# A change to a kernel

A Trainium2 kernel in raw Bass. Each change is traced through the code before it is run; then its result is given, and at the end why.

## The inputs

From the reference program:

~~~python
kernel_name = 'mk_perceiver_d1_seqx_r8_dd0bd0'
~~~

The reference program's inputs, by name, type and shape:

~~~text
x: float32 [32, 64, 128]
ctx_512: float32 [32, 1601, 64]
L0_xattn_ln1_g: float32 [128]
L0_xattn_ln1_b: float32 [128]
L0_xattn_ln2_g: float32 [128]
L0_xattn_ln2_b: float32 [128]
L0_xattn_a1_wq: float32 [16, 128, 32]
L0_xattn_a1_wk: float32 [16, 128, 32]
L0_xattn_a1_wv: float32 [16, 128, 32]
L0_xattn_a1_li1_w: float32 [512, 128]
L0_xattn_a1_li1_b: float32 [128]
L0_xattn_a1_lnx_g: float32 [128]
L0_xattn_a1_lnx_b: float32 [128]
L0_xattn_a1_lny_g: float32 [128]
L0_xattn_a1_lny_b: float32 [128]
L0_xattn_a1_ln3_g: float32 [128]
L0_xattn_a1_ln3_b: float32 [128]
L0_xattn_a1_li2_w: float32 [128, 512]
L0_xattn_a1_li2_b: float32 [512]
L0_xattn_a1_li3_w: float32 [512, 128]
L0_xattn_a1_li3_b: float32 [128]
L0_xattn_a2_wq: float32 [16, 128, 32]
L0_xattn_a2_wk: float32 [16, 64, 32]
L0_xattn_a2_wv: float32 [16, 64, 32]
L0_xattn_a2_li1_w: float32 [512, 128]
L0_xattn_a2_li1_b: float32 [128]
L0_xattn_a2_lnx_g: float32 [128]
L0_xattn_a2_lnx_b: float32 [128]
L0_xattn_a2_lny_g: float32 [64]
L0_xattn_a2_lny_b: float32 [64]
L0_xattn_a2_ln3_g: float32 [128]
L0_xattn_a2_ln3_b: float32 [128]
L0_xattn_a2_li2_w: float32 [128, 512]
L0_xattn_a2_li2_b: float32 [512]
L0_xattn_a2_li3_w: float32 [512, 128]
L0_xattn_a2_li3_b: float32 [128]
L0_attn_Wq: float32 [128, 128]
L0_attn_bq: float32 [128]
L0_attn_Wk1: float32 [128, 128]
L0_attn_bk1: float32 [128]
L0_attn_Wv: float32 [128, 128]
L0_attn_bv: float32 [128]
L0_attn_Wk2: float32 [128, 128]
L0_attn_bk2: float32 [128]
L0_attn_Wp: float32 [128, 128]
L0_attn_bp: float32 [128]
L0_ffn_shared_w1: float32 [256, 128]
L0_ffn_shared_w2: float32 [128, 256]
L0_ffn_expert_w1: float32 [8, 256, 128]
L0_ffn_expert_w2: float32 [8, 128, 256]
L0_ffn_router_w: float32 [8, 128]
L0_ffn_ln_gamma: float32 [128]
L0_ffn_ln_beta: float32 [128]
~~~

## The kernel

This version passes the check below. Parts that the changes do not touch are left out, as marked.

~~~python
from contextlib import ExitStack
import concourse.bass as bass
from concourse import mybir
F32 = mybir.dt.float32
F16 = mybir.dt.float16
ALU = mybir.AluOpType
ACT = mybir.ActivationFunctionType
AX = mybir.AxisListType
P = 128
B, S, C = 32, 64, 128
T, CY = 1601, 64
H, D = 16, 32
TOK = B * S
GROUPS = 4
GB = B // GROUPS
GT = GB * S // P
GN = GB * S
FF = 4 * C
FT = FF // P
HL, DL = 16, 8
NE, FE = 8, 256
NX = NE + 1
EPS = 1e-5
MAGIC_MIN_SCALE = 1e-5
SCORE_SCALE = float(D) ** -0.5
QUERY_SCALE = 0.125
TJ = (T + P - 1) // P
TLAST = T - (TJ - 1) * P
HB = 4
HS = H * S
EARLY = B - GB
class Chain:
    def __init__(self, eng, sem, base):
        self.eng, self.sem, self.base, self.n = eng, sem, base, 0
    def __call__(self, ins):
        self.n += 1
        ins.then_inc(self.sem, 1)
        self.eng.wait_ge(self.sem, self.base + self.n)
def spread(ap, shape):
    return ap.unsqueeze(len(ap.shape)).broadcast_to(shape)
def perceiver_kernel(nc, a, out):
    with ExitStack() as whole:
        def sb(name, shape, dt=F32, scope=whole):
            return scope.enter_context(nc.sbuf_tensor(name, shape, dt))
        ps = whole.enter_context(nc.psum_tensor("banks", [P, 8, 512], F32))
        w = {}
        w["ident"] = sb("ident", [P, P])
        w["ident16"] = sb("ident16", [P, P], F16)
        w["minus_half"] = sb("minus_half", [P, 16])
# ... lines 50 to 56 left out
        rows = ["xattn_ln1_g", "xattn_ln1_b", "xattn_ln2_g", "xattn_ln2_b", "xattn_a1_li1_b", "xattn_a1_li3_b",
                "xattn_a2_li1_b", "xattn_a2_li3_b", "attn_bp"]
# ... lines 59 to 68 left out
        w["before"] = sb("before", [P, P])
# ... lines 70 to 80 left out
        w["context"] = Context(nc, a, w, lambda n, s: sb("context_" + n, s),
                               lambda n: whole.enter_context(nc.semaphore("x_" + n)))
        w["ahead"] = Ahead(nc, w, ps, lambda n, s, d=F32: sb("ahead_" + n, s, d),
                           lambda n: whole.enter_context(nc.semaphore("o_" + n)))
# ... lines 85 to 96 left out
        w["inverse"] = Inverse(nc, w, lambda n, s: sb("inverse_" + n, s), lambda n: whole.enter_context(nc.semaphore("i_" + n)))
# ... lines 98 to 101 left out
def prepare_weights(nc, a, w, ps, sb):
    with ExitStack() as ctx:
        sem = lambda n: ctx.enter_context(nc.semaphore("p_" + n))
# ... lines 105 to 113 left out
        NT = TOK // P
# ... lines 115 to 118 left out
        var = sb("var", [P, 2, NT])
        rstd = sb("rstd", [P, 2, NT])
        var_ready, rstd_ready, x_normed = sem("var_ready"), sem("rstd_ready"), sem("x_normed")
# ... lines 122 to 124 left out
        pool_steps = sem("pool_steps")
# ... lines 126 to 136 left out
        SPREADS = [(0, 0), (0, 1), (1, 0), (0, 2), (1, 1), (0, 3), (1, 2), (1, 3)]
        spread_n = lambda k, q: SPREADS.index((k, q)) + 1
        tiles = lambda q: range(GT * q, GT * q + GT)
        def wait_taken(eng, n):
            of_dve = sum(by_vector[:n + 1])
            if of_dve:
                eng.wait_ge(by_dve, of_dve)
            eng.wait_ge(by_act, n + 1 - of_dve)
        with nc.Block() as block:
# ... lines 146 to 212 left out
            def _(pool):
                step = Chain(pool, pool_steps, 0)
                def blocks(name):
                    return w[name][:, :].rearrange("p (b j) -> p b j", b=2)
                def keep(name, op, base, pattern, mult, fill=0.0, ap=None):
                    v = blocks(name) if ap is None else ap
                    step(pool.affine_select(out=v, in_=v, compare_op=op, fill=fill, base=base, pattern=pattern,
                                            channel_multiplier=mult))
                def power(k, q):
                    cols = slice(GT * q, GT * q + GT)
                    pool.wait_ge(var_ready, spread_n(k, q))
                    pool.tensor_tensor(rstd[:, k, cols], var[:, k, cols], w["minus_half"][:, 0:GT], ALU.pow).then_inc(rstd_ready, 1)
                key_rows = w["keys"][:, :, :, :, :].rearrange("p q b r t -> p (q b r t)")
                value_rows = w["values"][:, :, :, :, :].rearrange("p b k j d -> p (b k j d)")
# ... lines 227 to 254 left out
            def _(dve):
                step = Chain(dve, dve_steps, 0)
                four = lambda t, q: t[:, GT * q:GT * q + GT, :]
                def moments(k, q, src):
                    for i in tiles(q):
                        nc.vector.bn_stats(stats[:, i, :], src[:, i, :])
                    dve.drain()
                    for i in tiles(q):
                        last = nc.vector.bn_aggr(mv[:, i, :], stats[:, i, :])
                    step(last)
                    cols = slice(GT * q, GT * q + GT)
                    scale, shift = (1.0 + EPS, EPS * EPS) if k == 0 else (1.0, EPS)
                    nc.vector.tensor_scalar(var[:, k, cols], mv[:, cols, 1], scale, shift, ALU.mult, ALU.add).then_inc(var_ready, 1)
                def first(q):
                    dve.wait_ge(x_in[q], 16)
                    moments(0, q, x)
                def apply(k, q, src):
                    dve.wait_ge(rstd_ready, spread_n(k, q))
                    for i in tiles(q):
                        last = nc.vector.tensor_scalar(n0[:, i, :], src[:, i, :], mv[:, i, 0:1], rstd[:, k, i:i + 1], ALU.subtract, ALU.mult)
                    return last
                def second(q):
                    step(apply(0, q, x))
                    if q == 0:
                        dve.wait_ge(ln1_in, 32)
                    step(nc.vector.tensor_tensor(four(n0, q), four(n0, q), wide_row(w, "L0_xattn_ln1_g"), ALU.mult))
                    step(nc.vector.tensor_tensor(four(w["x3"], q), four(n0, q), wide_row(w, "L0_xattn_ln1_b"), ALU.add))
                    moments(1, q, w["x3"])
                def third(q):
                    apply(1, q, w["x3"]).then_inc(x_normed, 1)
# ... lines 285 to 321 left out
            def _(pe):
                pe.wait_ge(attn_in, attn_n[0])
                pe.wait_ge(pool_steps, 2)
                ident = w["ident"]
                for n, (kind, k) in enumerate(items):
# ... lines 327 to 364 left out
class Norms:
    def __init__(self, nc, sb, var_ready, rstd_ready, per, tag, tiles=GT):
        self.nc, self.per, self.var_ready, self.rstd_ready, self.tiles = nc, per, var_ready, rstd_ready, tiles
        self.stats = sb("stats_" + tag, [P, tiles, 6])
        self.mv = sb("mv_" + tag, [P, tiles, 2])
        self.var = sb("var_" + tag, [P, tiles])
        self.rstd = sb("rstd_" + tag, [P, tiles])
    def moments(self, dve, step, src, twice=False):
        nc = self.nc
        for i in range(self.tiles):
            last = nc.vector.bn_stats(self.stats[:, i, :], src[:, i, :])
        dve.drain()
        for i in range(self.tiles):
            last = nc.vector.bn_aggr(self.mv[:, i, :], self.stats[:, i, :])
        step(last)
        scale, shift = (1.0 + EPS, EPS * EPS) if twice else (1.0, EPS)
        nc.vector.tensor_scalar(self.var[:, :], self.mv[:, :, 1], scale, shift, ALU.mult, ALU.add).then_inc(self.var_ready, 1)
    def apply(self, dve, g, k, dst, src):
        dve.wait_ge(self.rstd_ready, g * self.per + (k + 1))
        for i in range(self.tiles):
            last = self.nc.vector.tensor_scalar(dst[:, i, :], src[:, i, :], self.mv[:, i, 0:1], self.rstd[:, i:i + 1],
                                                ALU.subtract, ALU.mult)
        return last
    def on_vector(self, dve, step, g, k, dst, src):
        self.moments(dve, step, src)
        return self.apply(dve, g, k, dst, src)
    def on_pool(self, pool, g, k, minus_half):
        pool.wait_ge(self.var_ready, g * self.per + (k + 1))
        pool.tensor_tensor(self.rstd[:, :], self.var[:, :], minus_half[:, 0:self.tiles], ALU.pow).then_inc(self.rstd_ready, 1)
def wide_row(w, name, tiles=GT):
    i = w["row_of"][name]
    return w["row"][:, i:i + 1, :].broadcast_to([P, tiles, C])
def latent_self_attention(nc, a, w, ps, sb):
    with ExitStack() as ctx:
        sem = lambda n: ctx.enter_context(nc.semaphore("s_" + n))
# ... lines 400 to 402 left out
        xnT = sb("xnT", [P, GN])
# ... lines 404 to 416 left out
        var_ready, rstd_ready = sem("var_ready"), sem("rstd_ready")
        xy_ready = sem("xy_ready")
        items_filled, items_by_act, items_by_dve = sem("items_filled"), sem("items_by_act"), sem("items_by_dve")
        scored, shifted, exped, normed, masked = (sem("scored"), sem("shifted"), sem("exped"), sem("normed"), sem("masked"))
# ... lines 421 to 427 left out
        NORMS = 3
        norms = Norms(nc, sb, var_ready, rstd_ready, NORMS, "s")
        pairs = GT
        QUERY, KEY, VALUE, ITEMS = 0, 4, 8, 12
        TURN, SUMS = 7, 6
        HID = 4
        vec = lambda n: w["vec"][:, w["vec_of"]["L0_xattn_" + n]:w["vec_of"]["L0_xattn_" + n] + 1]
        ON_PE = """turn3 scores0 scores1 hid0 hid1 scores2 scores3 hid2 hid3 mlp turn_probs0 item0 sums0 turn_probs1 item1
                   sums1 out0 turn_probs2 item2 sums2 out1 turn_probs3 item3 sums3 out2 out3 item4 turnq item5 item6 item7
                   item8 item9 item10 item11"""
        ON_ACT = """turn3 exp0 exp1 hid0 hid1 hid2 hid3 exp2 features probs0 exp3 item0 att0 probs1 item1 att1 probs2 item2
                    att2 probs3 item3 att3 item4 turnq item5 item6 item7 item8 item9 item10 item11"""
        ON_DVE = """resid shift0 shift1 normalise0 shift2 normalise1 shift3 take4 normalise2 normalise3 moments4 item0 item1 apply4
                    item2 item3 moments5 apply5 start moments3 item4 item5 item6 apply3 item7 item8 item9 item10 item11"""
        ON_POOL = "mask0 mask1 mask2 mask3 power4 keep4 power5 power3"
        BEFORE = ("turn3", "hid", "mlp", "resid", "take4", "moments4", "apply4", "keep4", "moments5", "apply5", "turnq", "power4", "power5")
        NEXT = ("item", "features")
        def stages(order, kinds):
            named = []
            for word in order.split():
                name = word if word in BEFORE or word in ("moments3", "apply3", "power3") else word.rstrip("0123456789")
                kind = "before" if name in BEFORE else "next" if name in NEXT else "this"
                if kind in kinds:
                    named.append((name, int(word[len(name):] or 0)))
            return named
        LAST_ON_PE = """turn3 scores0 scores1 hid0 hid1 scores2 scores3 hid2 hid3 mlp turn_probs0 query0 sums0 turn_probs1 query1 sums1
                        out0 turn_probs2 query2 sums2 out1 turn_probs3 query3 sums3 out2 out3 turned0 turned1 turnq"""
        LAST_ON_ACT = """turn3 exp0 exp1 hid0 hid1 hid2 hid3 exp2 probs0 exp3 query0 att0 probs1 query1 att1 probs2 query2
                         att2 probs3 query3 att3 turned0 turned1 turnq"""
        LAST_ON_DVE = """resid shift0 shift1 normalise0 shift2 normalise1 shift3 take4 normalise2 normalise3 means0 query0 moments4 query1
                         apply4 query2 moments5 query3 variances0 apply5 start means1 moments3 turned0 turned1 variances1 long0 apply3"""
        LAST_ON_POOL = "mask0 mask1 clear mask2 mask3 power4 centre0 keep4 power5 scale0 split0 centre1 power3"
        END_ON_PE = """long0 long1 long2 turn3 long3 hid0 hid1 long4 hid2 long5 hid3 long6 long7 mlp next0 next1
                       short0 short2 short4 short6 rest0 rest1 rows turnq"""
        END_ON_ACT = "turn3 hid0 hid1 hid2 hid3 long0 long1 long2 long3 long4 long5 long6 long7 next0 next1 turnq"
        END_ON_DVE = """long1 resid long2 long3 long4 long5 long6 long7 take4 moments4 next0 next1 short0 short2 apply4 short4 moments5
                        short6 rest0 rest1 rows apply5"""
        END_ON_POOL = "scale1 split1 power4 keep4 power5"
        AHEAD = ("query", "turned", "long", "next", "short", "rest", "rows")
        ahead = w["ahead"]
        def named(order):
            for word in order.split():
                name = word if word in BEFORE or word in ("moments3", "apply3", "power3") else word.rstrip("0123456789")
                yield name, int(word[len(name):] or 0)
        def item_of(stage, p):
            return ("turn" if stage == "turned" else stage), p
        def passes(engine, order, walk, last, end):
            walk(stages(" ".join(w for w in order.split() if w.startswith("item")), ("next",)), -1)
            walk(stages(order, ("this", "next")), 0)
            with engine.Fori(0, GROUPS - 2) as g:
                walk(stages(order, ("before", "this", "next")), g + 1)
            walk(named(last), GROUPS - 1)
            walk(named(end), GROUPS)
        assert GT == 4
        def item_parts(n):
            bank = n % 4
            if n < KEY:
                return [[(queries[S * h:S * h + S, n, :], ps[S * h:S * h + S, bank, :])] for h in range(2)]
            if n < VALUE:
                block = lambda r: (keys[D * r:D * r + D, n - KEY, :, r, :], ps[D * r:D * r + D, bank, :].rearrange("p (b t) -> p b t", b=GB))
                return [[block(0), block(1)], [block(2), block(3)]]
            rows = lambda j: slice(S * j, S * j + S)
            m = 2 * (n - VALUE)
            return [[(values[rows(j), m + u, :, j, :], ps[rows(j), bank, 256 * u:256 * u + 256].rearrange("p (k d) -> p k d", d=D)) for u in range(2)]
                    for j in range(2)]
        context = w["context"]
        with nc.Block() as block:
            @block.sync
            def _(sp):
                for x in range(2):
                    context.load(sp, x, x)
                ahead.place_max(sp, 0, 0)
            @block.gpsimd
            def _(pool):
                def walk(order, x):
                    for stage, p in order:
                        if stage == "mask":
                            pool.wait_ge(normed, x * pairs + (p + 1))
                            pool.tensor_tensor(prob[:, p, :, :], prob[:, p, :, :],
                                               w["later"][:, :].unsqueeze(1).broadcast_to([P, H, S]), ALU.mult).then_inc(masked, 1)
                        elif stage == "power3":
                            norms.on_pool(pool, x, 0, w["minus_half"])
                        elif stage == "clear":
                            pool.wait_ge(scored, GROUPS * pairs)
                            pool.wait_ge(masked, x * pairs + 2)
                            context.clear(pool)
                        elif stage == "centre":
                            context.centre(pool, p, p)
                        elif stage == "scale":
                            context.scale(pool, p, p)
                        elif stage == "split":
                            context.split(pool, p, p)
                        elif stage == "keep4":
                            pool.wait_ge(x3_ready, x)
                            pool.tensor_copy(w["x3"][:, bass.ds((x - 1) * GT, GT), :], x3[:, :, :]).then_inc(x3_kept, 1)
                        else:
                            norms.on_pool(pool, x - 1, 1 if stage == "power4" else 2, w["minus_half"])
                pool.sem_inc(x3_kept, 1)
                passes(pool, ON_POOL, walk, LAST_ON_POOL, END_ON_POOL)
            @block.vector
            def _(dve):
                tt = nc.vector.tensor_tensor
                four = lambda b: ps[:, b, :].rearrange("p (i c) -> p i c", i=GT)
                THIS, LATE = 14, 4
                def walk(order, x):
# ... lines 533 to 535 left out
                    for stage, p in order:
                        if stage == "shift":
                            dve.wait_ge(scored, x * pairs + (p + 1))
                            sc = ps[:, 2 * (p % 2):2 * (p % 2) + 2, :].rearrange("p k (h t) -> p (k h) t", t=S)
                            step(nc.vector.tensor_reduce(mx[:, p % 2, :], sc, AX.X, ALU.max))
                            tt(prob[:, p, :, :], sc, spread(mx[:, p % 2, :], [P, H, S]), ALU.subtract).then_inc(shifted, 1)
                        elif stage == "normalise":
                            dve.wait_ge(exped, x * pairs + (p + 1))
                            step(nc.vector.tensor_reduce(den[:, p % 2, :], prob[:, p, :, :], AX.X, ALU.add))
                            step(nc.vector.reciprocal(rden[:, p % 2, :], den[:, p % 2, :]))
# ... lines 546 to 553 left out
                        elif stage == "moments3":
                            dve.wait_ge(started, x + 1)
                            dve.wait_ge(attended_pair, x * pairs + pairs)
                            step(tt(xo[:, :, :], xo[:, :, :], four(SUMS), ALU.add))
                            norms.moments(dve, step, xo)
# ... lines 559 to 593 left out
            def _(act):
                act.sem_inc(q_taken, 1)
                def features(x):
                    src = w["xqT"][:, bass.ds(x * GN, GN)]
                    act.activation(xnT[:, :], src, ACT.Identity, scale=vec("a1_lnx_g"), bias=vec("a1_lnx_b")).then_inc(xy_ready, 1)
                    act.activation(ynT[:, :], src, ACT.Identity, scale=vec("a1_lny_g"), bias=vec("a1_lny_b")).then_inc(xy_ready, 1)
                def walk(order, x):
                    for stage, p in order:
                        if stage == "exp":
                            act.wait_ge(shifted, x * pairs + (p + 1))
                            act.activation(prob[:, p, :, :], prob[:, p, :, :], ACT.Exp, scale=SCORE_SCALE).then_inc(exped, 1)
                        elif stage == "probs":
                            act.wait_ge(probs_turned, x * pairs + (p + 1))
                            if p >= 2:
                                act.wait_ge(summed, x * pairs + (p - 1))
                            act.copy(probT[:, p % 2, :, :], ps[:, HID:HID + 2, :].rearrange("p k (h s) -> p (k h) s", s=P)).then_inc(probT_ready, 1)
                        elif stage == "att":
                            act.wait_ge(summed, x * pairs + (p + 1))
                            if p >= 2:
                                act.wait_ge(attended_pair, x * pairs + (p - 1))
                            act.copy(att[:, p % 2, :, :], ps[:, TURN, :].rearrange("p (k s) -> p k s", s=P)).then_inc(att_ready, 1)
                        elif stage == "features":
                            act.wait_ge(items_filled, (x + 1) * ITEMS)
                            features(x + 1)
                        elif stage == "item":
                            act.wait_ge(items_filled, (x + 1) * ITEMS + (p + 1))
                            for dst, src in item_parts(p)[0]:
                                last = act.copy(dst, src)
                            last.then_inc(items_by_act, 1)
                        elif stage == "turn3":
                            act.wait_ge(n3_turned, x)
                            act.activation(h3T[:, :], ps[:, TURN, :], ACT.Identity, scale=vec("a1_ln3_g"), bias=vec("a1_ln3_b")).then_inc(h3_ready, 1)
                        elif stage == "hid":
                            act.wait_ge(hid_filled, (x - 1) * FT + (p + 1))
                            act.activation(hid[:, p, :], ps[:, HID + p % 2, :], ACT.Gelu, bias=w["li2_b"]["a1"][:, p:p + 1]).then_inc(hid_ready, 1)
                        elif stage == "turnq":
                            act.wait_ge(q_turned, x)
                            act.activation(w["xqT"][:, bass.ds((x - 1) * GN, GN)], ps[:, TURN, :], ACT.Identity, scale=vec("a2_lnx_g"),
                                           bias=vec("a2_lnx_b")).then_inc(q_taken, 1)
                        elif stage in AHEAD:
                            ahead.raise_to_act(act, *item_of(stage, p))
                features(0)
                passes(act, ON_ACT, walk, LAST_ON_ACT, END_ON_ACT)
                act.wait_ge(q_taken, GROUPS + 1)
            @block.tensor
            def _(pe):
                ident = w["ident"]
                def turn(src, done):
                    for i in range(GT):
                        last = nc.tensor.transpose(ps[:, TURN, P * i:P * i + P], src[:, i, :], ident[:, :])
                    last.then_inc(done, 1)
                def walk(order, x):
                    y = x - 1
                    for stage, p in order:
                        if stage == "item":
                            if p == 0:
                                pe.wait_ge(xy_ready, (x + 1) * 2 + 2)
                                if not (isinstance(x, int) and x < 0):
                                    pe.wait_ge(shifted, x * pairs + pairs)
                            if p >= 4:
                                pe.wait_ge(items_by_act, (x + 1) * ITEMS + (p - 3))
# ... lines 655 to 665 left out
                        elif stage == "scores":
# ... lines 667 to 669 left out
                            else:
                                pe.wait_ge(shifted, x * pairs + (p - 1))
                            for q in range(H // 4):
                                for u in range(2):
# ... lines 674 to 678 left out
                        elif stage == "turn_probs":
                            pe.wait_ge(masked, x * pairs + (p + 1))
                            if p >= 1:
                                pe.wait_ge(probT_ready, x * pairs + p)
                            flat = prob[:, p, :, :].rearrange("p (k j) t -> p k (j t)", j=2)
                            for k in range(H // 2):
                                last = nc.tensor.transpose(ps[:, HID + k // 4, P * (k % 4):P * (k % 4) + P], flat[:, k, :], ident[:, :])
                            last.then_inc(probs_turned, 1)
                        elif stage == "sums":
                            pe.wait_ge(probT_ready, x * pairs + (p + 1))
                            if p >= 1:
                                pe.wait_ge(att_ready, x * pairs + p)
                            for k in range(H // 2):
                                for u in range(2):
# ... lines 693 to 696 left out
                        elif stage == "out":
                            pe.wait_ge(att_ready, x * pairs + (p + 1))
                            if p == 0 and not (isinstance(x, int) and x == 0):
                                pe.wait_ge(mlp_taken, x)
# ... lines 701 to 721 left out
                        elif stage == "turnq":
                            pe.wait_ge(q_normed, x)
                            if not (isinstance(x, int) and x == GROUPS):
                                pe.wait_ge(att_ready, x * pairs + pairs)
                            turn(n0, q_turned)
                        elif stage in AHEAD:
                            if (stage, p) == ("query", 0):
                                pe.wait_ge(shifted, GROUPS * pairs)
                            ahead.put(pe, *item_of(stage, p))
                passes(pe, ON_PE, walk, LAST_ON_PE, END_ON_PE)
class Inverse:
    def __init__(self, nc, w, sb, sem):
        self.nc, self.w = nc, w
        flat = w["keys"][:, :, :, :, :].rearrange("p q b r t -> p (q b r t)")
        self.spread = flat[:, 8 * TJ * CY + HS:8 * TJ * CY + HS + 512]
        self.den = sb("den", [P, 2, 512 // P])
        self.out = nc.dram_tensor("inverse_rows", (B, 2, 512), F32, kind="Internal").ap()
        self.den_in, self.den_inv, self.inv_in, self.spread_in, self.scaled = (
            sem("den_in"), sem("den_inv"), sem("inv_in"), sem("spread_in"), sem("scaled"))
    def row(self, x, half):
        return self.w["attended"][CY * half:CY * half + 1, x, :]
    def fetch(self, sp, x):
        if x:
            sp.wait_ge(self.inv_in, 32 * x)
        for half in range(2):
            sp.dma_start(self.den[:, half, :], self.row(x, half)).then_inc(self.den_in, 16)
    def invert(self, dve, x):
        dve.wait_ge(self.den_in, 32 * x + 32)
        self.nc.vector.reciprocal(self.den[:, :, :], self.den[:, :, :]).then_inc(self.den_inv, 1)
    def hand_out(self, sp, x):
        sp.wait_ge(self.den_inv, x + 1)
        for half in range(2):
            sp.dma_start(self.out[x, half, :].rearrange("(p c) -> p c", p=P), self.den[:, half, :]).then_inc(self.inv_in, 16)
        sp.wait_ge(self.inv_in, 32 * x + 32)
        if x:
            sp.wait_ge(self.scaled, x)
        for half in range(2):
            sp.dma_start(self.spread[CY * half:CY * half + CY, :], self.out[x, half, :].partition_broadcast(CY)).then_inc(self.spread_in, 16)
    def scale(self, pool, x):
        pool.wait_ge(self.spread_in, 32 * x + 32)
        att = self.w["attended"][:, x, :]
        pool.tensor_tensor(att, att, self.spread, ALU.mult).then_inc(self.scaled, 1)
class Context:
# ... lines 765 to 779 left out
        self.var = sb("var", [P, TJ])
        self.rstd = sb("rstd", [P, TJ])
        self.raw_in = [sem(f"raw_in{k}") for k in range(2)]
        self.raw_free, self.mean_ready, self.squares_ready, self.var_ready = (
            sem("raw_free"), sem("mean_ready"), sem("squares_ready"), sem("var_ready"))
        self.pool_steps, self.ctx_ready, self.parts_ready, self.parts_turned = (
            sem("pool_steps"), sem("ctx_ready"), sem("parts_ready"), sem("parts_turned"))
        self.dve_steps, self.high_ready = sem("dve_steps"), sem("high_ready")
    def load(self, sp, x, slot):
        sp.wait_ge(self.raw_free, x + 1)
        src = self.a["ctx_512"][bass.ds(x, 1), :, :].rearrange("o t c -> (o t) c")
        sp.dma_start(self.raw[:, slot % 2, 0:TJ - 1, :], src[0:P * (TJ - 1), :].rearrange("(p j) c -> p j c", j=TJ - 1)).then_inc(self.raw_in[slot % 2], 16)
        sp.dma_start(self.raw[0:TLAST, slot % 2, TJ - 1, :], src[P * (TJ - 1):T, :]).then_inc(self.raw_in[slot % 2], 16)
    def clear(self, pool):
        pool.memset(self.raw[64:P, :, TJ - 1, :], 0.0).then_inc(self.raw_free, 1)
        pool.wait_ge(self.raw_free, 1)
        pool.memset(self.ones[:, :], 1.0).then_inc(self.pool_steps, 1)
        pool.wait_ge(self.pool_steps, 1)
        pool.sem_inc(self.raw_free, 1)
    def normalise(self, pool, x, slot):
        self.centre(pool, x, slot)
        self.scale(pool, x, slot)
    def centre(self, pool, x, slot):
        n = self.n[:, slot, :, :]
        pool.wait_ge(self.mean_ready, x + 1)
        pool.tensor_tensor(n, self.raw[:, slot % 2, :, :], spread(self.mean[:, slot % 2, :], [P, TJ, CY]), ALU.subtract).then_inc(self.raw_free, 1)
        pool.wait_ge(self.raw_free, x + 3)
        pool.tensor_tensor(self.squares, n, n, ALU.mult).then_inc(self.squares_ready, 1)
    def scale(self, pool, x, slot):
        base = x * 2 + 1
        n = self.n[:, slot, :, :]
        pool.wait_ge(self.var_ready, x + 1)
        pool.tensor_tensor(self.rstd[:, :], self.var[:, :], self.w["minus_half"][:, 0:TJ], ALU.pow).then_inc(self.pool_steps, 1)
        pool.wait_ge(self.pool_steps, base + 1)
        pool.tensor_tensor(n, n, spread(self.rstd[:, :], [P, TJ, CY]), ALU.mult).then_inc(self.pool_steps, 1)
        pool.wait_ge(self.pool_steps, base + 2)
        pool.tensor_tensor(n[:, :, 0:1], spread(self.ones[:, :], [P, TJ, 1]), spread(self.ones[:, :], [P, TJ, 1]), ALU.mult).then_inc(self.ctx_ready, 1)
    def split(self, pool, x, slot):
        n = self.n[:, slot, :, :]
        pool.wait_ge(self.ctx_ready, x + 1)
        if not (isinstance(x, int) and x == 0):
            pool.wait_ge(self.parts_turned, x)
        places = ((slice(0, TJ - 1), slice(0, TJ - 1), slice(TJ - 1, 2 * TJ - 2)),
                  (slice(TJ - 1, TJ), slice(2 * TJ - 2, 2 * TJ - 1), slice(2 * TJ - 1, 2 * TJ)))
        for tiles, high, low in places:
            m = tiles.stop - tiles.start
            pool.tensor_tensor(self.parts[:, high, :], n[:, tiles, :], spread(self.ones[:, tiles], [P, m, CY]), ALU.mult).then_inc(self.high_ready, 1)
        for k, (tiles, high, low) in enumerate(places):
            pool.wait_ge(self.high_ready, x * 2 + (k + 1))
            pool.tensor_tensor(self.parts[:, low, :], n[:, tiles, :], self.parts[:, high, :], ALU.subtract).then_inc(self.parts_ready, 1)
    def means(self, dve, x, slot):
        dve.wait_ge(self.raw_in[slot % 2], (x - slot % 2) * 16 + 32)
        self.nc.vector.tensor_reduce(self.total[:, :], self.raw[:, slot % 2, :, :], AX.X, ALU.add).then_inc(self.dve_steps, 1)
        dve.wait_ge(self.dve_steps, x * 2 + 1)
        self.nc.vector.tensor_scalar(self.mean[:, slot % 2, :], self.total[:, :], 1.0 / CY, None, ALU.mult).then_inc(self.mean_ready, 1)
    def variances(self, dve, x):
        dve.wait_ge(self.squares_ready, x + 1)
        self.nc.vector.tensor_reduce(self.square_sum[:, :], self.squares, AX.X, ALU.add).then_inc(self.dve_steps, 1)
        dve.wait_ge(self.dve_steps, x * 2 + 2)
        self.nc.vector.tensor_scalar(self.var[:, :], self.square_sum[:, :], 1.0 / CY, EPS, ALU.mult, ALU.add).then_inc(self.var_ready, 1)
PAIRS = TJ // 2
LOW, LAST = P * PAIRS, 2 * P * PAIRS
def slots(item):
    return 2 if item[0] in ("long", "short") else 1
class Ahead:
    BANKS = 4
    def __init__(self, nc, w, ps, sb, sem):
        self.nc, self.w, self.ps, self.context = nc, w, ps, w["context"]
        self.ctx_T = sb("ctx_T", [P, HB, TJ * P], F16)
        self.q = sb("q", [P, 2, HB, HS], F16)
        self.q_hi, self.q_lo = self.q[:, 0, :, :], self.q[:, 1, :, :]
        self.part_max = sb("part_max", [P, H // 2, 5])
        self.neg_max = sb("neg_max", [P, H // 2])
        self.max_rows = sb("max_rows", [H // 2, P], F16)
        self.filled, self.done, self.high_done, self.copied = sem("filled"), sem("done"), sem("high_done"), sem("copied")
        self.max_ready, self.rows_ready, self.rows_in = sem("max_ready"), sem("rows_ready"), sem("rows_in")
        self.taken = {}
    def take(self, engine, item):
        n = self.taken.get(engine, 0)
        self.taken[engine] = n + slots(item)
        return n, self.ps[:, n % self.BANKS, :], self.ps[:, (n + 1) % self.BANKS, :]
    def new_queries(self, t, k):
        return t[:, 0:2, :].rearrange("p b (h s) -> p h b s", h=H)[:, 4 * k:4 * k + 4, :, :]
    def place_max(self, sp, x, slot):
        sp.wait_ge(self.rows_ready, x + 1)
        for r in range(2):
            sp.dma_start(self.q_hi[CY * r:CY * r + 1, slot, :], self.max_rows[:, :]).then_inc(self.rows_in, 16)
# ... lines 867 to 881 left out
    def put_turn(self, k, bank):
        for j in range(8 * k, min(8 * k + 8, TJ)):
            last = self.nc.tensor.transpose(bank.bitcast(F16)[:, P * (j % 8):P * (j % 8) + P],
                                            self.context.parts[:, 2 * j:2 * j + 2, :].rearrange("p u c -> p (u c)"), self.w["ident16"][:, :])
        return last
    def put(self, pe, kind, k):
        n, bank, beside = self.take("pe", (kind, k))
        free = n + slots((kind, k)) - self.BANKS
        if free > 0:
            pe.wait_ge(self.done, free)
        if kind == "query":
            for h in range(4):
                last = self.nc.tensor.matmul(bank[:, P * h:P * h + P], self.w["query_fold"][:, 4 * k + h, :, :].rearrange("p u c -> p (u c)"),
                                             self.w["xqT"][:, 0:2 * S], start=True, stop=True)
        elif kind in ("turn", "next"):
            x = 0 if kind == "turn" else 1
            if k == 0:
                pe.wait_ge(self.context.parts_ready, x * 2 + 2)
            last = self.put_turn(k, bank)
        elif kind == "rows":
            pe.wait_ge(self.max_ready, 1)
            last = self.nc.tensor.transpose(bank[0:H // 2, 0:P], self.neg_max[:, :], self.w["ident"][:, :])
        else:
            if (kind, k) == ("long", 0):
                pe.wait_ge(self.done, n)
            last = self.put_scores((kind, k), bank, beside, 0)
        last.then_inc(self.filled, slots((kind, k)))
# ... lines 909 to 911 left out
    def raise_to_act(self, act, kind, k):
        n, bank, beside = self.take("act", (kind, k))
        if kind == "query":
            act.wait_ge(self.filled, n + 1)
            act.copy(self.new_queries(self.q_hi, k), bank.rearrange("p (h b s) -> p h b s", h=4, b=2)).then_inc(self.high_done, 1)
        elif kind in ("turn", "next"):
            act.wait_ge(self.filled, n + 1)
            m, slot = (P * 8, P * (TJ - 8))[k], 0 if kind == "turn" else 1
            act.copy(self.ctx_T[:, slot, P * 8 * k:P * 8 * k + m], bank.bitcast(F16)[:, 0:m]).then_inc(self.copied, 1)
    def take_max(self, item, bank, beside, done):
        reduce, part_max, k = self.nc.vector.tensor_reduce, self.part_max, item[1]
        if item[0] == "long":
            reduce(part_max[:, k, 0:1], bank, AX.X, ALU.max).then_inc(done, 1)
            return reduce(part_max[:, k, 1:2], beside, AX.X, ALU.max)
        if item[0] == "short":
            two = lambda b: b.rearrange("p (k t) -> p k t", k=2)
            reduce(part_max[:, k:k + 2, 2], two(bank), AX.X, ALU.max).then_inc(done, 1)
            return reduce(part_max[:, k:k + 2, 3], two(beside), AX.X, ALU.max)
        return reduce(part_max[:, 4 * k:4 * k + 4, 4], bank[:, 0:4 * TLAST].rearrange("p (k t) -> p k t", k=4), AX.X, ALU.max)
    def maxima(self, dve, done, n):
        dve.wait_ge(done, n)
        self.nc.vector.tensor_reduce(self.neg_max[:, :], self.part_max[:, :, :], AX.X, ALU.max, negate=True).then_inc(self.max_ready, 1)
    def take_on_vector(self, dve, kind, k):
        n, bank, beside = self.take("dve", (kind, k))
        if kind == "rows":
            self.maxima(dve, self.done, n)
        dve.wait_ge(self.filled, n + slots((kind, k)))
        if kind in ("turn", "next"):
            dve.wait_ge(self.copied, (0 if kind == "turn" else 2) + k + 1)
            dve.sem_inc(self.done, 1)
            return
        if kind == "query":
            dve.wait_ge(self.high_done, k + 1)
            last = self.nc.vector.tensor_tensor(self.new_queries(self.q_lo, k), bank.rearrange("p (h b s) -> p h b s", h=4, b=2),
                                                self.new_queries(self.q_hi, k), ALU.subtract)
        elif kind == "rows":
            last = self.nc.vector.tensor_copy(self.max_rows[:, :], bank[0:H // 2, 0:P])
        else:
            last = self.take_max((kind, k), bank, beside, self.done)
        last.then_inc(self.done, 1)
        if kind == "rows":
            dve.wait_ge(self.done, n + 1)
            dve.sem_inc(self.rows_ready, 1)
def cross_attention(nc, a, w, ps, sb):
    RING, SCORE, SUM = 4, 0, 7
    HELD = 6
    SUMS_AFTER = ({2: (0, 1), 4: (2, 3), 6: (4, 5), 8: (6, 7), 10: (8, 9), 12: (10, 11, 12)},
                  {4: (0, 1, 2, 3), 8: (4, 5, 6, 7), 10: (8, 9), 12: (10, 11, 12)})
    with ExitStack() as ctx:
        sem = lambda n: ctx.enter_context(nc.semaphore("c_" + n))
        context = w["context"]
# ... lines 963 to 990 left out
        rows = [("rows",)]
# ... lines 992 to 1009 left out
        ITEMS = sum(slots(item) for i in range(HB) for step in schedule(i, False) for item in step[0] + step[1])
        QUERIES = HB
        PASSES = B // HB
        class Ring:
            def __init__(self, base):
                self.base, self.n = base, 0
            def take(self, item):
                n = self.n
                self.n += slots(item)
                return n
        def part_of(new, k):
            return new[:, :, 256 * k:256 * k + 256]
        def slot_of(x):
            return x % HB
        def held(x, tile):
            return 2 * ((x * (PAIRS + 1) + tile // 2) % (HELD // 2)) + tile % 2
        def sums_before(x, j):
            t = min(j, TJ - 1) // 2 - HELD // 2
            return x * TJ + 2 * t + 2 if t >= 0 else (x - 1) * TJ + min(2 * (t + PAIRS + 1) + 2, TJ)
        with nc.Block() as block:
            @block.sync
            def _(sp):
                def place_queries(n, slot):
                    sp.wait_ge(queries_ready, n + 1)
                    for new, q in ((new_hi, q_hi), (new_lo, q_lo)):
                        for r in range(2):
                            for u in range(2):
                                sp.dma_start(q[CY * u:CY * u + CY, slot:slot + 2, 512 * r:512 * r + 512], new[CY * r:CY * r + CY, :, :]).then_inc(queries_in, 16)
                def load_ffn():
                    sp.dma_start(w1[:, 0:2, :], a["L0_ffn_shared_w1"].rearrange("(k p) d -> p k d", p=P)).then_inc(ffn_in, 16)
                    sp.dma_start(w1[:, 2:, :], a["L0_ffn_expert_w1"].rearrange("e (k p) d -> p (e k) d", p=P)).then_inc(ffn_in, 16)
                    sp.dma_start(w2[:, 0, :], a["L0_ffn_shared_w2"]).then_inc(ffn_in, 16)
                    sp.dma_start(w2[:, 1:, :], a["L0_ffn_expert_w2"].rearrange("e d f -> d e f")).then_inc(ffn_in, 16)
# ... lines 1043 to 1062 left out
                def one_pass(g, last):
                    for i in range(HB):
                        if not (last and i >= HB - 2):
                            if g or i:
                                pool.wait_ge(summed, (g * HB + i) * TJ)
                            context.normalise(pool, g * HB + (i + 2), slot_of(i + 2))
                            context.split(pool, g * HB + (i + 2), slot_of(i + 2))
                        if g or i:
                            inverse.scale(pool, g * HB + i - 1)
                        ternaries(g * HB + i)
                t1 = w["t1T"][:, :, :]
                t2 = w["t2T"][:, :, :].rearrange("p (e k) c -> p e (k c)", k=2)
                def ternaries(x):
                    if x == 3:
                        pool.wait_ge(compared, 6)
                        pool.tensor_tensor(w2, w2, low2, ALU.subtract).then_inc(ternary, 1)
                        pool.wait_ge(ternary, 1)
                        pool.tensor_tensor(t2, w2, spread(w["s2"][:, :], [P, NX, FE]), ALU.mult).then_inc(ternary, 1)
                    elif x == 4:
                        pool.wait_ge(compared, 12)
                        pool.tensor_tensor(t1, w1, low1, ALU.subtract).then_inc(ternary, 1)
# ... lines 1084 to 1089 left out
            def _(dve):
# ... lines 1091 to 1117 left out
                def handle(ring, item, x, i):
                    n = 2 if item[0] in ("turn", "both") else 1
                    if item[0] == "rows":
                        ahead.maxima(dve, ring_done, ring.base + ring.n)
                    take(ring, item, x + n, slot_of(i + n))
# ... lines 1123 to 1141 left out
                def compare(n):
# ... lines 1143 to 1150 left out
                    if n % 9 == 2:
                        dve.wait_ge(limits, done + 3)
                        nc.vector.tensor_scalar(scale[:, :], half[:, :], 1.0 / width, MAGIC_MIN_SCALE, ALU.mult, ALU.max).then_inc(limits, 1)
                        dve.wait_ge(limits, done + 4)
                        nc.vector.tensor_scalar(half[:, :], scale[:, :], 0.5, None, ALU.mult).then_inc(limits, 1)
                        nc.vector.tensor_scalar(neg[:, :], scale[:, :], -0.5, None, ALU.mult).then_inc(limits, 1)
                    if n % 9 == 3:
                        dve.wait_ge(limits, done + 6)
                    if 3 <= n % 9 < 6:
                        tt(lt[:, third, :], wt[:, third, :], spread(neg[:, third], [P, each, width]), ALU.is_lt).then_inc(compared, 1)
# ... lines 1161 to 1167 left out
            def _(act):
                act.sem_inc(exp_done, 2)
                act.sem_inc(sum_out, 1)
                def high_both(n, base, k, m):
                    act.wait_ge(ring_filled, base + (n + 1))
                    if m:
                        act.wait_ge(queries_in, 128 * m)
                    act.copy(part_of(new_hi, k), ps[:, RING + n % 3, :].rearrange("p (b n) -> p b n", b=2)).then_inc(hi_done, 1)
                def turned_out(n, base, k, slot):
                    act.wait_ge(ring_filled, base + (n + 1))
                    m = (P * 8, P * (TJ - 8))[k]
                    act.copy(ctx_T[:, slot, P * 8 * k:P * 8 * k + m], ps[:, RING + n % 3, :].bitcast(F16)[:, 0:m]).then_inc(turn_copied, 1)
                def sums_out(x):
                    act.wait_ge(summed, x * TJ + TJ)
                    act.copy(w["attended"][:, bass.ds(x, 1), :].rearrange("p o n -> p (o n)"), ps[:, SUM, :]).then_inc(sum_out, 1)
                def one_pass(g, last):
                    ring = Ring(g * ITEMS)
                    for i in range(HB):
                        x = g * HB + i
                        for j, (early, late) in enumerate(schedule(i, last)):
# ... lines 1188 to 1193 left out
                            if j < TJ - 1:
                                e = held(x, j - j % 2)
                                act.activation(expd[:, e:e + 2, 512 * (j % 2):512 * (j % 2) + 512], two,
                                               ACT.Exp, scale=SCORE_SCALE / QUERY_SCALE).then_inc(exp_done, 1)
                            else:
                                act.activation(expd[0:TLAST, held(x, j), :], two[0:TLAST, :, :].rearrange("p k n -> p (k n)"),
                                               ACT.Exp, scale=SCORE_SCALE / QUERY_SCALE).then_inc(exp_done, 1)
                            for item in early + late:
                                n = ring.take(item)
# ... lines 1203 to 1238 left out
                        last = nc.tensor.transpose(ps[0:H // 2, RING + n % 3, 0:P], neg_max[:, :], w["ident"][:, :])
# ... lines 1240 to 1243 left out
                def put_ahead(ring, item, x, i):
                    n = 2 if item[0] in ("turn", "both") else 1
                    put(ring, item, x + n, slot_of(i + n))
# ... lines 1247 to 1263 left out
                def tile_sum(x, i, j):
                    m = P if j < TJ - 1 else TLAST
                    k = held(x, j)
                    pe.wait_ge(exp_done, x * TJ + (j - j % 2 + 4 if j < TJ - 1 else j + 3))
                    if j == 0:
                        pe.wait_ge(sum_out, x + 1)
                        pe.wait_ge(ctx_ready, x + 1)
                    for half in range(2):
                        last = nc.tensor.matmul(ps[CY * half:CY * half + CY, SUM, :], ctx_n[0:m, slot_of(i), j, :],
                                                expd[0:m, k, 512 * half:512 * half + 512], start=(j == 0), stop=(j == TJ - 1))
                    last.then_inc(summed, 1)
# ... lines 1275 to 1292 left out
def finish_tokens(nc, a, out, w, ps, sb):
    with ExitStack() as ctx:
        sem = lambda n: ctx.enter_context(nc.semaphore("f_" + n))
        HELD = 4
# ... lines 1297 to 1312 left out
        after = w["ahead"].ctx_T[:, :, :].rearrange("p b n -> p (b n)").bitcast(F32)
        q2, q2b, err, o1, o2, acc = [after[:, GT * C * k:GT * C * k + GT * C].rearrange("p (i c) -> p i c", i=GT) for k in range(6)]
        pairs = spare[:, 0:4, :].rearrange("p (u k) n -> p u (k n)", u=2)
# ... lines 1316 to 1327 left out
        dve_steps, pool_steps = sem("dve_steps"), sem("pool_steps")
        both_ready, const_filled, fold_ready = sem("both_ready"), sem("const_filled"), sem("fold_ready")
        var_ready, rstd_ready = sem("var_ready"), sem("rstd_ready")
# ... lines 1331 to 1346 left out
        INV = float(C) ** -0.5
        UP, DOWN, RING, HALVES, SUMS, TURN = 0, 1, 2, 4, 6, 7
# ... lines 1349 to 1354 left out
        this = lambda kind, *arg: [(kind, 0) + arg]
# ... lines 1356 to 1360 left out
        FRONT = several("proj", *range(GT)) + then("keep") + T1 + T2 + then("moments", 0) + then("power", 0) + then("added") + then("apply", 0)
# ... lines 1362 to 1364 left out
        FIRST = this("prev") + halves(0) + several("proj", 0, 1) + halves(1) + several("proj", 2, 3) + halves(2) + then("keep") + then("moments", 0)
# ... lines 1366 to 1369 left out
        BODY = this("prev") + [("logits", -1)] + halves(0) + then("proj", 0) + up(0) + halves(1) + then("proj", 1) + gate + up(1)
# ... lines 1371 to 1377 left out
        TAIL = [("logits", -1)] + up(0, 1) + gate + up(2, 3)
        TAIL += [s for e in range(NX) for s in down(e) + up(*range(2 * e + 4, min(2 * e + 6, 2 * NX)))]
        EXPERTS = ("up", "down", "logits")
        def program():
            for kind, at, *arg in FRONT:
                yield kind, 0, arg
            for x in range(GROUPS):
                for kind, at, *arg in BODY if x else FIRST:
                    if 0 <= x + at < GROUPS:
                        yield kind, x + at, arg
            for kind, at, *arg in TAIL:
                yield kind, GROUPS - 1, arg
        def up_bank(y, n):
            return UP if n % 2 or (n < 10 and y < GROUPS - 1) else HALVES + 1
        def down_bank(y, e):
            return HALVES if e % 2 == 0 and (e > 2 or y == GROUPS - 1) else DOWN
        def turn_bank(done):
            return (UP, DOWN, HALVES, HALVES + 1)[done % 4]
        with nc.Block() as block:
# ... lines 1397 to 1404 left out
                def store(y):
                    sp.wait_ge(acc_done, y * NX + (NX + 2))
                    sp.dma_start(ov[:, bass.ds(y * GT, GT), :], acc[:, :, :]).then_inc(out_stored, 16)
# ... lines 1408 to 1560 left out
            def _(act):
                def walk():
                    for kind, x, arg in program():
# ... lines 1564 to 1585 left out
                        elif kind == "logits":
                            act.wait_ge(logits_shifted, y + 1)
                            act.activation(exp_l[:, :, :], shifted_l[:, :, :], ACT.Exp).then_inc(logits_exped, 1)
                        elif kind == "up":
                            e, k = n // 2, n % 2
# ... lines 1591 to 1731 left out
_OUT = ((B, S, C), "float32")
def kernel(**inputs):
# ... lines 1734 to 1738 left out
    for name, value in inputs.items():
        value = np.ascontiguousarray(value)
        arrays[f"in_{name}"] = value
        args[name] = nc.dram_tensor(f"in_{name}", value.shape, mybir.dt.from_np(value.dtype), kind="ExternalInput").ap()
    out = nc.dram_tensor("out_x", _OUT[0], mybir.dt.from_np(np.dtype(_OUT[1])), kind="ExternalOutput").ap()
# ... lines 1744 to 1747 left out
~~~

## The check

Each version is built for the chip and then run in the instruction-level simulator with its race detector on. The run must end, and the outputs must be finite and agree with the reference within bounds. A version can fail by a data race, a semaphore race, a deadlock, NaN or inf, wrong values, a read of memory that it has not written, or a refusal by the build. The simulator fills memory that was never written with NaN and refuses most reads of bytes that still belong to an earlier tile.

## Change 1, to the kernel above

~~~diff
--- before.py
+++ after.py
@@ -454,15 +454,15 @@
                         out0 turn_probs2 query2 sums2 out1 turn_probs3 query3 sums3 out2 out3 turned0 turned1 turnq"""
         LAST_ON_ACT = """turn3 exp0 exp1 hid0 hid1 hid2 hid3 exp2 probs0 exp3 query0 att0 probs1 query1 att1 probs2 query2
                          att2 probs3 query3 att3 turned0 turned1 turnq"""
-        LAST_ON_DVE = """resid shift0 shift1 normalise0 shift2 normalise1 shift3 take4 normalise2 normalise3 means0 query0 moments4 query1
-                         apply4 query2 moments5 query3 variances0 apply5 start means1 moments3 turned0 turned1 variances1 long0 apply3"""
-        LAST_ON_POOL = "mask0 mask1 clear mask2 mask3 power4 centre0 keep4 power5 scale0 split0 centre1 power3"
-        END_ON_PE = """long0 long1 long2 turn3 long3 hid0 hid1 long4 hid2 long5 hid3 long6 long7 mlp next0 next1
+        LAST_ON_DVE = """resid shift0 shift1 normalise0 shift2 normalise1 shift3 means0 take4 normalise2 variances0 normalise3 moments4
+                         query0 query1 apply4 query2 moments5 query3 start means1 apply5 moments3 turned0 turned1 long0 apply3"""
+        LAST_ON_POOL = "clear mask0 mask1 centre0 mask2 root0 mask3 power4 scale0 split0 keep4 power5 centre1 power3"
+        END_ON_PE = """long0 long1 turn3 long2 hid0 hid1 long3 hid2 long4 hid3 long5 mlp long6 long7 next0 next1
                        short0 short2 short4 short6 rest0 rest1 rows turnq"""
-        END_ON_ACT = "turn3 hid0 hid1 hid2 hid3 long0 long1 long2 long3 long4 long5 long6 long7 next0 next1 turnq"
-        END_ON_DVE = """long1 resid long2 long3 long4 long5 long6 long7 take4 moments4 next0 next1 short0 short2 apply4 short4 moments5
-                        short6 rest0 rest1 rows apply5"""
-        END_ON_POOL = "scale1 split1 power4 keep4 power5"
+        END_ON_ACT = "turn3 hid0 hid1 hid2 hid3 table long0 long1 long2 long3 long4 long5 long6 long7 next0 next1 turnq"
+        END_ON_DVE = """long1 variances1 long2 long3 resid long4 long5 take4 moments4 long6 long7 next0 next1 short0 apply4 short2 moments5
+                        short4 short6 apply5 rest0 rest1 rows"""
+        END_ON_POOL = "root1 scale1 split1 power4 keep4 power5"
         AHEAD = ("query", "turned", "long", "next", "short", "rest", "rows")
         ahead = w["ahead"]
         def named(order):
@@ -509,10 +509,11 @@
                             norms.on_pool(pool, x, 0, w["minus_half"])
                         elif stage == "clear":
                             pool.wait_ge(scored, GROUPS * pairs)
-                            pool.wait_ge(masked, x * pairs + 2)
                             context.clear(pool)
                         elif stage == "centre":
                             context.centre(pool, p, p)
+                        elif stage == "root":
+                            context.root(pool, p)
                         elif stage == "scale":
                             context.scale(pool, p, p)
                         elif stage == "split":
@@ -626,6 +627,8 @@
                         elif stage == "hid":
                             act.wait_ge(hid_filled, (x - 1) * FT + (p + 1))
                             act.activation(hid[:, p, :], ps[:, HID + p % 2, :], ACT.Gelu, bias=w["li2_b"]["a1"][:, p:p + 1]).then_inc(hid_ready, 1)
+                        elif stage == "table":
+                            act.activation(xnT[:, 0:1], w["ident"][:, 0:1], ACT.Exp)
                         elif stage == "turnq":
                             act.wait_ge(q_turned, x)
                             act.activation(w["xqT"][:, bass.ds((x - 1) * GN, GN)], ps[:, TURN, :], ACT.Identity, scale=vec("a2_lnx_g"),
@@ -798,6 +801,7 @@
         pool.sem_inc(self.raw_free, 1)
     def normalise(self, pool, x, slot):
         self.centre(pool, x, slot)
+        self.root(pool, x)
         self.scale(pool, x, slot)
     def centre(self, pool, x, slot):
         n = self.n[:, slot, :, :]
@@ -805,11 +809,12 @@
         pool.tensor_tensor(n, self.raw[:, slot % 2, :, :], spread(self.mean[:, slot % 2, :], [P, TJ, CY]), ALU.subtract).then_inc(self.raw_free, 1)
         pool.wait_ge(self.raw_free, x + 3)
         pool.tensor_tensor(self.squares, n, n, ALU.mult).then_inc(self.squares_ready, 1)
+    def root(self, pool, x):
+        pool.wait_ge(self.var_ready, x + 1)
+        pool.tensor_tensor(self.rstd[:, :], self.var[:, :], self.w["minus_half"][:, 0:TJ], ALU.pow).then_inc(self.pool_steps, 1)
     def scale(self, pool, x, slot):
         base = x * 2 + 1
         n = self.n[:, slot, :, :]
-        pool.wait_ge(self.var_ready, x + 1)
-        pool.tensor_tensor(self.rstd[:, :], self.var[:, :], self.w["minus_half"][:, 0:TJ], ALU.pow).then_inc(self.pool_steps, 1)
         pool.wait_ge(self.pool_steps, base + 1)
         pool.tensor_tensor(n, n, spread(self.rstd[:, :], [P, TJ, CY]), ALU.mult).then_inc(self.pool_steps, 1)
         pool.wait_ge(self.pool_steps, base + 2)
~~~

### Trace

1. Hunks in order.
- LAST_ON_DVE: `means0` goes before `take4`, `variances0` before `normalise3`, queries after `moments4`, `start means1` before `apply5`; `variances1` leaves.
- LAST_ON_POOL: `clear` goes first, `centre0` before `mask2`, new `root0`, and `scale0 split0` before `keep4 power5`.
- END_ON_PE: the long items and turn3/hid/mlp are re-interleaved. END_ON_ACT gets `table`. END_ON_DVE gets `variances1`, and `resid`, `take4`, `moments4`, `apply4`, `moments5`, `apply5` move. END_ON_POOL gets `root1`.
- Pool walk: the `masked` wait before `context.clear` goes; a `root` branch appears.
- ACT walk: `table` writes `xnT[:, 0:1]`.
- Context: `root` is split from `scale`; `normalise` calls it.

2. Is the removed `pool.wait_ge(masked, x * pairs + 2)` needed? At x=3 it is 14, met by mask1. With `clear` ahead of mask0 it would never be met, so it had to go. What the memset overwrites depends on where `raw` lies, which is left out. Inverse places its spread at `8 * TJ * CY + HS` of the keys' flat view, with 512 columns: 8*13*64 = 6656, plus 1024, plus 512 = 8192, exactly 4*8*4*64. That suggests raw, n, squares and parts lie in the first 6656 words of keys. Their readers are the scores matmuls, and `pool.wait_ge(scored, GROUPS * pairs)` = 16 covers all of group 3. The masks read only prob and `later`, and prob is still needed after mask1, so the old wait could not have freed it. The kept wait covers the printed evidence.

3. Does `clear` first block anything? scored 16 needs scores3 on PE, which waits `shifted` 12+2 = 14, from shift1. PE before it has turn3, scores0, scores1, hid0, hid1, scores2, none of which takes a group-3 mask. The first PE stage needing `masked` is turn_probs0, later. No cycle.

4. Loads: load(0) waits raw_free 1, load(1) waits 2. clear's memset gives 1, its own wait follows, and the sem_inc gives 2. centre0 increments to 3 and waits 0+3; centre1 gives 4 and waits 4. Counts hold.

5. LAST, DVE against Pool. means0 waits raw_in[0] 32, independent of masks. centre0 waits mean_ready 1 and follows mask0 and mask1, which need normed 13 and 14; normalise0 and normalise1 precede means0. variances0 waits squares_ready 1 from centre0; DVE has already done normalise2, and Pool does centre0 before mask2. root0 waits var_ready 1 from variances0. mask3 waits normed 16 from normalise3, which follows variances0 and depends on exp3. On ACT exp3 follows probs0, which needs turn_probs0 and so mask0, already passed. It closes.

6. take4 needs the mlp on PE, placed before turn_probs0 and fed by hid3. ACT does hid0 to hid3 before exp2, needing nothing later. normalise2 needs exp2, which follows shift2. moments4 precedes power4; apply4 comes after both. moments5 precedes power5. keep4 now follows scale0 and split0, whose waits (pool_steps 2 and 3, ctx_ready 1, high_ready 1 and 2) are all met on Pool. centre1 waits mean_ready 2 from means1, which follows moments5. power3 waits moments3, after means1. No cycle.

7. Context semaphores. pool_steps: clear 1, root0 2, scale0 waits 2, raises 3 and waits 3; root1 4, scale1 waits 4. The printed dve_steps counts: means0 1, variances0 2, means1 3, variances1 4, matching waits 1, 2, 3, 4.

8. Are single buffers overwritten early? rstd: root1 follows scale0's wait on 3, after its multiply. var: variances1 waits squares_ready 2 from centre1, which Pool issues after scale0 waited for root0. squares: centre1 waits means1, which follows variances0's wait on dve_steps 2. square_sum: variances0's tensor_scalar signals var_ready 1, which root0 waits for before centre1. total: means0's reader signals mean_ready, behind squares_ready 1. All ordered by semaphores.

9. Does moving `start` ahead of `apply5` break data? Its body is left out. moments3 waits `started`, then adds into xo, so start seems to form xo; apply5 normalises with mv and rstd and feeds n0 to `turn(n0, q_turned)`. The norm statistics stay right, since moments3 still follows apply5. Whether start touches apply5's source is not printed; the source is presumably x3, so this remains a small risk. The Chain base uses THIS and LATE; no step moves between walks except variances1, which uses Context's own semaphore.

10. Ring order. PE takes query0-3 (n 0..3), turned0-1 (4, 5), long0 at 6, and DVE and ACT take the same sequence. In END, long2 (n=10) waits done 8, from DVE long0, in LAST. DVE then runs apply3, which turn3 needs, then long1 and variances1. long3 (12) needs done 10 from long1; hid0 and hid1 come from ACT. long4 (14) needs 12 from long2. resid waits after long3; no printed PE wait in turn3 or hid names it. take4 waits for mlp, which PE issues after long5; DVE has long4 and long5 before take4, so they agree. long6 (18) needs done 16, long7 (20) needs 18, both before take4.

11. next0 (22) waits parts_ready 4 from split1: root1 needs variances1, early on DVE; scale1 and split1 follow, and split1's parts_turned 1 comes from the turned items. power4 follows, with moments4 already issued, so apply4 after short0 is met. keep4 waits x3_ready 4 from apply4, power5 waits moments5, and apply5 comes before rest0. PE turnq is last. Shorts take 24, 26, 28, 30, rests 32 and 33, rows 34, in equal order. No deadlock.

12. `table`: `xnT[:, 0:1]` was read by PE item matmuls of group 3. ACT waited `items_filled` up to the twelfth item before copying, so those reads have ended, and the write by features is behind xy_ready. The column is not read again in printed code. Exp of 0 or 1 is finite, and SBUF to SBUF is legal on ACT. It has no increment, but a later `turnq` activation does, ACT is strict FIFO by the Trainium skill's ScalarE queue description, and q_taken is awaited at the end. The name parses as ("table", 0).

13. `root` in normalise waits var_ready x+1 and raises pool_steps exactly as the removed lines did, so cross attention's sequence is unchanged. ALU.pow on [P, TJ] is the same instruction as before.

14. Weighing: all traced orders close. The riskiest new access is clear's memset without the masked wait, closed by `pool.wait_ge(scored, GROUPS * pairs)`. The unseen body of start is the residue. The forecast is that the version passes.

Verdict before the run: it passes the check (chance of passing: 82 in 100).

### Result

The version failed with a semaphore race.

~~~text
SemaphoreRace: DVE (I-1254) increments semaphore 113:o_done from 22 to 23 and is not ordered after PE (I-2482)'s wait for it >= 20, which can be met by DVE (I-1248) (incremented it to 20) and also by this update: on hardware the wait may pass after either.
~~~

## Trying a fix

Item sizes put query0-3 at n 0 to 3, turned0-1 at 4 and 5, long0-7 at 6 to 20, next0 at 22 and next1 at 23. PE's wait for 20 is next1's: 23 + 1 - 4. I-1248 is long6's second reduce, I-1254 next0's bare `dve.sem_inc(self.done, 1)`. That increment waits on `filled` 23 and `copied` 3; through them it knows only next0's PE wait, `done` 19, not 20. The sequencer does not wait for long6 and long7 to complete. Before, `take4 moments4`, with a drain, stood between long7 and next0; END_ON_DVE now puts both ahead of long6. next1's increment and short0's wait for 22 share the slip. The increment needs every earlier one complete: `done` at n. Placed in the branch, this covers turned and next and keeps the new order.

~~~diff
--- before.py
+++ after.py
@@ -944,4 +944,5 @@
         if kind in ("turn", "next"):
             dve.wait_ge(self.copied, (0 if kind == "turn" else 2) + k + 1)
+            dve.wait_ge(self.done, n)
             dve.sem_inc(self.done, 1)
             return
~~~

The new waits are for 4, 5, 22 and 23, each already issued earlier by DVE itself, so none can deadlock. Each bare increment then follows all the increments that PE's waits for 20 and 22 count. No count changes, and later increments follow the new waits on DVE. What remains is a second fault that the stop hid, most likely in the later short and rest stages or the left-out bodies around `start` and `apply5`. Chance of passing: 86 in 100.

The patched version passed the check.

The pass confirms that waiting for `done` at n cures this race; the patched version was not run on a chip. The count needed is 22, at next0. At next1 and turned1 the wait adds nothing beyond the bare increment before it. It gives up issuing next0's increment while long7's reduces still run. Keeping `take4 moments4` after long7 would probably also do, at the cost of part of the new order. That moments4 drains is inferred, since its branch is left out.

## Why change 1 failed

The Trainium skill's PSUM page gives the ground: a sequencer-only increment is by itself no completion signal for engine work issued before it; it needs a wait or a drain that covers that work. An increment that a wait did not count, but by which it can also be met, is safe only when ordered after that wait or after the increments it counted. `Norms.moments` has `dve.drain()` and `step(last)`, which likely gave that order before the change.

On a chip. The bare increment may be the twentieth, and next1 may write bank 3 (23 % 4) while long6 still reads it (19 % 4). A chip permits the overlap, though transposes and an ACT copy come first, so whether it is ever hit is unclear (not run).

The trace in hindsight. Steps 10 and 11 visited the place but tested only whether each count is eventually reached. Step 11's "rests 32 and 33, rows 34, in equal order. No deadlock" took equal item order as enough. It never quoted `dve.sem_inc(self.done, 1)` in `take_on_vector`, nor asked what shows the earlier reduces complete when it fires. Step 1 noted that take4 and moments4 move, yet no step listed the drain and waits that likely leave the gap before next0. Setting the new `long6 long7 next0` beside `dve.drain()` in `Norms.moments` would have shown it. Step 14 named clear's memset as the riskiest access; the message names another place, and the patched version passes with that memset untouched. Step 12's unsignalled `table` write did no harm: nothing printed reads that column later and the patched version passes with the write in it.

To carry over. When work is moved away from a spot just before a bare `sem_inc` on a semaphore that engine instructions also increment, check, for each wait that could count it, that something still orders it after the increments which that wait counts, or after the wait itself; matching totals and item order do not.
